# Four transformer layers with attention, routed experts and gated cross-attention

A Trainium2 kernel in raw Bass, and a series of changes to it. Each change is traced through the code, then its result is given.

The kernel loads its constants, then `layer0` runs one `nc.Fori` pass per batch: attention, top-8 routing over 64 experts, and a scatter of token numbers into the DRAM table `taken_d`. `experts` loads that table into `taken` and works through 32 expert pairs with a ring of two buffers: Pool gathers token rows, PE multiplies, ScalarE and VectorE finish, and SP moves weights and results. `layers1to3` again loops over the batches, gathers the expert rows and runs the three remaining layers on the same engines. Semaphores order the engines inside a pass. The context manager `zeroed(since)` ends a batch pass by clearing the semaphores declared from index `since` on and by an all-engine barrier.

## The inputs

The reference program's inputs, by name, type and shape:

~~~text
x: float32 [4, 512, 256]
ctx_1024: float32 [4, 512, 256]
mask_BxS2_if1: int32 [4, 512]
mask_BxS2_bk0: bool [4, 512]
g_xattn: float32 [4]
g_ffn: float32 [4]
L0_xattn_Wq: float32 [256, 256]
L0_xattn_bq: float32 [256]
L0_xattn_Wk: float32 [256, 256]
L0_xattn_bk: float32 [256]
L0_xattn_Wv: float32 [256, 256]
L0_xattn_bv: float32 [256]
L0_xattn_Wo: float32 [256, 256]
L0_xattn_bo: float32 [256]
L0_ffn_gate_w: float32 [64, 256]
L0_ffn_w_gate: float32 [64, 192, 256]
L0_ffn_w_up: float32 [64, 192, 256]
L0_ffn_w_down: float32 [64, 256, 192]
L1_xattn_igate_w: float32 [4, 768]
L1_xattn_igate_b: float32 [4]
L1_xattn_fgate_w: float32 [4, 768]
L1_xattn_fgate_b: float32 [4]
L1_xattn_out_w: float32 [256]
L1_ffn_w_router: float32 [256]
L1_ffn_W1: float32 [256, 1024]
L1_ffn_b1: float32 [1024]
L1_ffn_W2: float32 [1024, 256]
L1_ffn_b2: float32 [256]
L2_xattn_ln_g: float32 [256]
L2_xattn_ln_b: float32 [256]
L2_xattn_cln_g: float32 [256]
L2_xattn_cln_b: float32 [256]
L2_xattn_Wq: float32 [256, 1024]
L2_xattn_Wkv: float32 [256, 128]
L2_xattn_Wo: float32 [1024, 256]
L2_xattn_Wff1: float32 [256, 2048]
L2_xattn_Wff2: float32 [1024, 256]
L2_ffn_Wp1: float32 [256, 128]
L2_ffn_bp1: float32 [128]
L2_ffn_Wp2: float32 [128, 8]
L2_ffn_bp2: float32 [8]
L2_ffn_W1: float32 [8, 256, 512]
L2_ffn_b1: float32 [8, 512]
L2_ffn_W2: float32 [8, 512, 256]
L2_ffn_b2: float32 [8, 256]
L2_ffn_Wo: float32 [256, 256]
L2_ffn_bo: float32 [256]
L3_xattn_g1: float32 [256]
L3_xattn_b1: float32 [256]
L3_xattn_g2: float32 [256]
L3_xattn_b2: float32 [256]
L3_xattn_Wq: float32 [256, 1024]
L3_xattn_Wkv: float32 [256, 2048]
L3_xattn_Wout: float32 [1024, 256]
L3_ffn_weight: float32 [256, 256]
L3_ffn_bias: float32 [256]
~~~

## The kernel

This version passes the check below. Parts that the changes do not touch are left out, as marked.

~~~python
from contextlib import ExitStack, contextmanager
import concourse.bass as bass
import numpy as np
from concourse import mybir
F32 = mybir.dt.float32
BF16 = mybir.dt.bfloat16
I32 = mybir.dt.int32
U32 = mybir.dt.uint32
ALU = mybir.AluOpType
ACT = mybir.ActivationFunctionType
AX = mybir.AxisListType
P = 128
B, S, D = 4, 512, 256
NT = S // P
DC = D // P
TOK = B * S
BANK = 512
LN_EPS = 1e-5
H0, DK0 = 16, 16
HPAD = 32
QUADS = H0 * HPAD // P
E, TOPK, CAP, INTER = 64, 8, 64, 192
PAIRS = E // 2
IH = INTER // 2
SLOTS = E * CAP
# ... lines 26 to 28 left out
KEEP = S // 2
H2, DH2 = 16, 64
INNER = H2 * DH2
HP = H2 // 2
FF2 = 4 * D
FFC = FF2 // P
NAV, E2, FE2 = 128, 8, 512
FEC = FE2 // P
KEYS3 = 2 * S
QMAX = 127.0
ROUND = 12582912.0
RSQRT_BITS, RSQRT_STEPS = 1597463007.0, 3
# ... lines 41 to 43 left out
    def __init__(self, eng, sem):
        self.eng, self.sem, self.n = eng, sem, 0
    def __call__(self, ins):
        self.n += 1
        ins.then_inc(self.sem, 1)
        self.eng.wait_ge(self.sem, self.n)
# ... lines 50 to 67 left out
def attention(nc, sem, name, ps, ident, heads, groups, nk, q_of, k_of, v_of, rows, mask, bufs, out,
# ... lines 69 to 73 left out
    np_ = len(probs)
    per = NT * heads
    steps = groups * per
    scores_ready = sem(name + "_scores_ready")
    least_ready = sem(name + "_least_ready")
    exp_ready = sem(name + "_exp_ready")
    probs_ready = sem(name + "_probs_ready")
    turned = sem(name + "_turned")
    turned_kept = sem(name + "_turned_kept")
    av_ready = sem(name + "_av_ready")
# ... lines 84 to 87 left out
    def where(n):
        g, r = divmod(n, per)
        return g, r // heads, r % heads
    def scores(n):
        return ps[:, (n % ring) * banks:(n % ring + 1) * banks, :].rearrange("p b k -> p (b k)")
    before = {}
    first_jobs = []
    if jobs:
        first_jobs = jobs(0)
        for g in range(1, groups):
            for i, job in enumerate(jobs(g)):
                before.setdefault((g - 1) * per + 1 + i, []).append(job)
    count = [0]
    def tensor(pe):
        done = [0]
        def project(job):
            if done[0]:
                pe.wait_ge(jobs_kept, done[0])
            job[0]().then_inc(jobs_ready, 1)
            done[0] += 1
        def score(n):
            g, qt, s = where(n)
            if jobs and n % per == 0:
                pe.wait_ge(jobs_kept, len(first_jobs) * (g + 1))
            if n >= ring:
# ... lines 113 to 117 left out
        def turn(n):
            pe.wait_ge(probs_ready, n + 1)
            for kb in range(banks):
                m = n * banks + kb
                if m >= 2:
                    pe.wait_ge(turned_kept, m - 1)
                for c in range(4):
                    kc = kb * 4 + c
                    last = nc.tensor.transpose(ps[:, 4 + m % 2, c * P:(c + 1) * P],
                                               probs[n % np_][:, kc * P:(kc + 1) * P], ident)
                last.then_inc(turned, 1)
        def values(g):
            pe.wait_ge(turned_kept, (g + 1) * per * banks)
            if g:
                pe.wait_ge(av_kept, g)
            for kc in range(nk):
                for s in range(heads):
                    last = nc.tensor.matmul(ps[rows * s:rows * (s + 1), 6, :], v_of(g, s, kc),
                                            pt[:, s, kc, :], start=kc == 0, stop=kc == nk - 1)
            last.then_inc(av_ready, 1)
        if prep:
            prep(pe)
        for job in first_jobs:
            project(job)
        for n in range(min(lead, steps)):
            score(n)
        for n in range(steps):
            if n + lead < steps:
                score(n + lead)
            turn(n)
            for job in before.get(n, []):
                project(job)
            if n % per == 0 and n:
                values(n // per - 1)
        values(groups - 1)
    def vector(v):
        done = [0]
        def keep_job(job):
            v.wait_ge(jobs_ready, done[0] + 1)
            job[1]().then_inc(jobs_kept, 1)
            done[0] += 1
        def find(n):
            v.wait_ge(scores_ready, n + 1)
            x = scores(n)
            if mask is None:
                nc.vector.tensor_reduce(least[:, n % 8:n % 8 + 1], x, AX.X, ALU.min).then_inc(least_ready, 1)
            else:
                nc.vector.tensor_tensor_reduce(out=x, in0=x, in1=mask, scale=1.0, scalar=FMAX, op0=add,
                                               op1=ALU.min, accum_out=least[:, n % 8:n % 8 + 1])\
                    .then_inc(least_ready, 1)
        def divide(n):
            v.wait_ge(exp_ready, n + 1)
            nc.vector.reciprocal(recip[:, n % 8:n % 8 + 1], sums[:, n % 8:n % 8 + 1]).then_inc(recip_ready, 1)
            v.wait_ge(recip_ready, n + 1)
            p = probs[n % np_]
            nc.vector.tensor_scalar(p, p, recip[:, n % 8:n % 8 + 1], None, mult).then_inc(probs_ready, 1)
        def keep_values(g):
            v.wait_ge(av_ready, g + 1)
            nc.vector.tensor_copy(out[:, g, :], ps[:, 6, :]).then_inc(av_kept, 1)
        for job in first_jobs:
            keep_job(job)
        for n in range(steps + 1):
            if n < steps:
                find(n)
            if n:
                divide(n - 1)
            for job in before.get(n - 2, []):
                keep_job(job)
            if n % per == 3 and n > per:
                keep_values(n // per - 1)
        keep_values(groups - 1)
    def scalar(act):
        def exponent(n):
            act.wait_ge(least_ready, n + 1)
            if n >= np_:
                act.wait_ge(turned, (n - np_ + 1) * banks)
            nc.scalar.activation(probs[n % np_], scores(n), ACT.Exp, bias=least[:, n % 8:n % 8 + 1],
                                 scale=-1.0, accum_out=sums[:, n % 8:n % 8 + 1]).then_inc(exp_ready, 1)
        def keep_turned(n):
            g, qt, s = where(n)
            if n % per == 0 and g:
                act.wait_ge(av_ready, g)
            for kb in range(banks):
                m = n * banks + kb
                act.wait_ge(turned, m + 1)
                nc.scalar.activation(pt[:, s, kb * 4:kb * 4 + 4, qt * P:(qt + 1) * P],
                                     ps[:, 4 + m % 2, :].rearrange("p (c q) -> p c q", c=4),
# ... lines 205 to 211 left out
def program(nc, a, out):
    ctx = ExitStack()
    with ctx:
        every = []
        def sem(name):
            s = ctx.enter_context(nc.semaphore(name))
            every.append(s)
            return s
        def keep(name, shape, dt=F32):
            return ctx.enter_context(nc.sbuf_tensor(name, shape, dt))
        @contextmanager
        def zeroed(since):
            yield
            nc.sync.sem_clear(range(every[since].num, every[-1].num + 1))
            nc.all_engine_barrier()
        x1_d = nc.dram_tensor("x1_scratch", [B, P, NT, D], F32, kind="Internal").ap()
        rows_d = nc.dram_tensor("normed_rows", [TOK + P, D], F32, kind="Internal").ap()
        taken_d = nc.dram_tensor("slot_token", [SLOTS, 1], U32, kind="Internal").ap()
        y_d = nc.dram_tensor("expert_rows", [SLOTS, D], F32, kind="Internal").ap()
        ps = ctx.enter_context(nc.psum_tensor("ps", [P, 8, BANK], F32))
# ... lines 232 to 255 left out
        with nc.sbuf_tensor("zero_rows", [P, D], F32) as zero_rows, \
                nc.sbuf_tensor("no_token", [P, PAIRS], U32) as no_token, nc.Block() as block:
            @block.sync
            def _(sp):
                sp.dma_start(consts[:, :, :], a["consts"]).then_inc(consts_in, 16)
                sp.dma_start(gates[:, :], a["gates"].partition_broadcast(P)).then_inc(consts_in, 16)
                sp.dma_start(vec[:, :, :], a["vec"].partition_broadcast(P)).then_inc(consts_in, 16)
                sp.wait_ge(fill_ready, 2)
                sp.dma_start(rows_d[TOK:TOK + P, :], zero_rows[:, :]).then_inc(fill_out, 16)
                sp.dma_start(taken_d.rearrange("(p n) o -> p (n o)", p=P), no_token[:, :]).then_inc(fill_out, 16)
                sp.wait_ge(fill_out, 32)
                sp.wait_ge(consts_in, 48)
            @block.vector
            def _(v):
                nc.vector.memset(zero_rows[:, :], 0.0).then_inc(fill_ready, 1)
                nc.vector.memset(no_token[:, :], TOK).then_inc(fill_ready, 1)
            @block.scalar
            def _(act):
                act.wait_ge(consts_in, 48)
                nc.scalar.activation(gates[:, :], gates[:, :], ACT.Tanh).then_inc(gates_ready, 1)
                act.wait_ge(gates_ready, 1)
        layer0(nc, a, ctx, sem, every, zeroed, locals())
        experts(nc, a, sem, locals())
        layers1to3(nc, a, sem, every, zeroed, locals(), out)
def layer0(nc, a, ctx_, sem, every, zeroed, G):
    ps, ident, upper, ones, keyrow = G["ps"], G["ident"], G["upper"], G["ones"], G["keyrow"]
# ... lines 282 to 285 left out
    with ExitStack() as ctx:
        def keep(name, shape, dt=F32):
            return ctx.enter_context(nc.sbuf_tensor(name, shape, dt))
# ... lines 289 to 312 left out
        before = keep("before", [P, NT + 1, E])
        m8 = keep("m8", [P, NT, TOPK])
        e8 = keep("e8", [P, NT, TOPK])
        k8 = keep("k8", [P, NT, TOPK])
        w8 = keep("w8", [P, NT, TOPK])
        off8 = keep("off8", [P, NT, TOPK])
        place8 = keep("place8", [P, NT, TOPK], U32)
        negm = keep("negm", [P, NT])
        s8 = keep("s8", [P, NT])
        r8 = keep("r8", [P, NT])
        junk = keep("junk0", [P, NT * TOPK, E])
        token_f = keep("token_f", [P, NT])
        token_i = keep("token_i", [P, NT], U32)
        w_in = sem("w0_in")
        before_zero = sem("before_zero")
        with nc.Block() as block:
            @block.sync
            def _(sp):
                for dst, n in ((wq, "L0_wq"), (wk, "L0_wk"), (wv, "L0_wv"), (wo, "L0_wo"), (wgate, "L0_gate")):
                    sp.dma_start(dst[:, :, :], a[n]).then_inc(w_in, 16)
                sp.dma_start(bqk[:, :, :], a["L0_bqk"]).then_inc(w_in, 16)
                sp.dma_start(bv[:, :], a["L0_bv"].partition_broadcast(P)).then_inc(w_in, 16)
                sp.dma_start(block16[:, :], a["block16"]).then_inc(w_in, 16)
                sp.dma_start(token_f[:, :], a["token"]).then_inc(w_in, 16)
                sp.wait_ge(w_in, 9 * 16)
            @block.vector
            def _(v):
                nc.vector.memset(before[:, 0, :], 0.0).then_inc(before_zero, 1)
                v.wait_ge(before_zero, 1)
        scattered = sem("scattered")
        since = len(every)
        x_in, ctxT_in, mask_in = sem("x0_in"), sem("ctxT0_in"), sem("mask0_in")
        order = sem("dve_order0")
        mask_ready = sem("mask0_ready")
        xn_ready = sem("xn0_ready")
        turned = sem("xn0_turned")
        xnT_ready = sem("xnT0_ready")
        prep_ready = sem("prep0_ready")
        prep_kept = sem("prep0_kept")
        out_ready = sem("out0_ready")
        rows_out = sem("rows0_out")
        logits_ready = sem("logits_ready")
        chosen = sem("chosen")
        exps = sem("exps0")
        before_ready = sem("before_ready")
        pos_ready = sem("pos_ready")
        placed = sem("placed")
        NPREP = 2 * DC + NT
        with nc.Fori(0, B) as b, zeroed(since), nc.Block() as block:
            def q_of(g, s, qt):
                return qT[:, (4 * g + s) // 8, qt * P:(qt + 1) * P]
            def k_of(g, s, kb):
                return kH[:, 4 * g + s, :]
            def v_of(g, s, kc):
                h = 4 * g + s
                return vh[:, kc, h * HPAD:(h + 1) * HPAD]
            att = attention(nc, sem, "a0", ps, ident, 4, QUADS, NT, q_of, k_of, v_of, HPAD, mask_add[:, :],
                            (probs, sums, recip, least, pt), oT)
            @block.sync
            def _(sp):
                sp.dma_start(xb[:, :, :], a["x"][b]).then_inc(x_in, 16)
                sp.dma_start(ctxT[:, :, :], a["ctxT"][b]).then_inc(ctxT_in, 16)
                sp.dma_start(mask_i[:, :], a["mask0"][b].partition_broadcast(P)).then_inc(mask_in, 16)
                sp.wait_ge(xn_ready, 2)
                sp.dma_start(x1_d[b], xb[:, :, :]).then_inc(rows_out, 16)
                sp.dma_start(rows_d[0:TOK, :].rearrange("(b t p) d -> b p t d", b=B, t=NT)[b],
                             xn[:, :, :]).then_inc(rows_out, 16)
                sp.wait_ge(rows_out, 32)
            @block.tensor
            def _(pe):
                def turn(k):
                    pe.wait_ge(xn_ready, k + 1)
                    for c in range(DC):
                        for t in range(NT):
                            last = nc.tensor.transpose(ps[:, c, t * P:(t + 1) * P],
                                                       xn[:, t, c * P:(c + 1) * P], ident)
                        last.then_inc(turned, 1)
                def prep(i, dst, pairs):
                    if i >= 4:
# ... lines 392 to 426 left out
                last.then_inc(pos_ready, 1)
            @block.scalar
            def _(act):
                def keep_turned(k):
                    for c in range(DC):
                        act.wait_ge(turned, k * DC + c + 1)
                        nc.scalar.activation(xnT[:, c, :], ps[:, c, :], ACT.Copy).then_inc(xnT_ready, 1)
                keep_turned(0)
                att[2](act)
                keep_turned(1)
                act.wait_ge(chosen, 1)
                for t in range(NT):
                    nc.scalar.activation(ex[:, t, :], lg[:, t, :], ACT.Exp, bias=negm[:, t:t + 1])
                    last = nc.scalar.activation(e8[:, t, :], m8[:, t, :], ACT.Exp, bias=negm[:, t:t + 1],
                                                accum_out=s8[:, t:t + 1])
                last.then_inc(exps, 1)
            @block.vector
            def _(v):
# ... lines 445 to 511 left out
                for t in range(NT):
                    for k in range(TOPK):
                        last = nc.vector.scalar_tensor_tensor(out=junk[:, t * TOPK + k, :], in0=key[:, t, :], scalar=k8[:, t, k:k + 1],
                                                              in1=ex[:, t, :], op0=ALU.is_equal, op1=mult,
                                                              accum_out=w8[:, t, k:k + 1])
                link(last)
                nc.vector.tensor_copy(weight8[:, bass.ds(b * NT, NT), :], w8[:, :, :])
                nc.vector.tensor_scalar(slot8[:, bass.ds(b * NT, NT), :], k8[:, :, :], -1.0, 0.0, add, ALU.max)
                link(nc.vector.tensor_scalar(off8[:, :, :], k8[:, :, :], 0.0, float(2 * SLOTS), ALU.is_equal, mult))
                nc.vector.scalar_tensor_tensor(out=place8[:, :, :], in0=k8[:, :, :], scalar=-1.0, in1=off8[:, :, :],
                                               op0=add, op1=add).then_inc(placed, 1)
                nc.vector.tensor_copy(token_i[:, :], token_f[:, :]).then_inc(placed, 1)
                v.wait_ge(placed, 2)
                link(nc.vector.tensor_scalar(token_f[:, :], token_f[:, :], float(S), None, add))
            @block.gpsimd
            def _(pool):
                pool.wait_ge(placed, 2)
                for t in range(NT):
                    for k in range(TOPK):
                        nc.gpsimd.indirect_dma_start(
                            taken_d[:, :], bass.IndirectOffsetOnAxis(place8[:, t, k:k + 1], 0), token_i[:, t:t + 1], None,
                            bounds_check=SLOTS - 1, oob_is_err=False).then_inc(scattered, 16)
                pool.wait_ge(scattered, (b + 1) * (NT * TOPK * 16))
def experts(nc, a, sem, G):
    ps, ident, taken, rows_d, taken_d, y_d = (G[k] for k in ("ps", "ident", "taken", "rows_d", "taken_d", "y_d"))
    RING = 2
    with ExitStack() as ctx:
        def keep(name, shape, dt=F32):
            return [ctx.enter_context(nc.sbuf_tensor(f"{name}_{i}", shape, dt)) for i in range(RING)]
        wgu = keep("wgu", [P, 2, DC, 2, INTER])
        wd = keep("wd", [IH, 2, 2, D])
        column = keep("column", [P, 1], U32)
        xg = keep("xg", [P, D])
        xgT = keep("xgT", [P, DC, P])
        silu = keep("silu", [IH, 4 * CAP])
        hT = keep("hT", [IH, 2, 2, CAP])
        y = keep("y", [P, D])
        taken_in = sem("taken_in")
        w_in = [sem(f"we_in_{i}") for i in range(RING)]
        column_ready = [sem(f"column_ready_{i}") for i in range(RING)]
        rows_in = [sem(f"xg_in_{i}") for i in range(RING)]
        turned = [sem(f"xg_turned_{i}") for i in range(RING)]
        xgT_ready = [sem(f"xgT_ready_{i}") for i in range(RING)]
        gu_ready = [sem(f"gu_ready_{i}") for i in range(RING)]
# ... lines 556 to 560 left out
        N = PAIRS // RING
        with nc.Block() as block:
            @block.sync
            def _(sp):
                sp.dma_start(taken[:, :], taken_d.rearrange("(p n) o -> p (n o)", p=P)).then_inc(taken_in, 16)
                for i in range(RING):
                    sp.dma_start(wgu[i][:, :, :, :, :], a["L0_wgu"][i]).then_inc(w_in[i], 16)
                    sp.dma_start(wd[i][:, :, :, :], a["L0_wd"][i]).then_inc(w_in[i], 16)
                y_rows = y_d.rearrange("(p r n) h -> r n p h", p=P, r=N)
                with sp.Fori(0, N - 1) as r:
                    for i in range(RING):
                        sp.wait_ge(y_ready[i], r + 1)
                        sp.dma_start(wgu[i][:, :, :, :, :], a["L0_wgu"][(r + 1) * RING + i]).then_inc(w_in[i], 16)
                        sp.dma_start(wd[i][:, :, :, :], a["L0_wd"][(r + 1) * RING + i]).then_inc(w_in[i], 16)
                        sp.wait_ge(y_kept[i], r + 1)
                        sp.dma_start(y_rows[r, i], y[i][:, :]).then_inc(y_out[i], 16)
                for i in range(RING):
                    sp.wait_ge(y_kept[i], N)
                    sp.dma_start(y_rows[N - 1, i], y[i][:, :]).then_inc(y_out[i], 16)
                for i in range(RING):
                    sp.wait_ge(y_out[i], 16 * N)
            @block.gpsimd
            def _(pool):
                pool.wait_ge(taken_in, 16)
                def gather(done, i, at):
                    nc.gpsimd.tensor_copy(column[i][:, :], taken[:, bass.ds(at, 1)]).then_inc(column_ready[i], 1)
                    pool.wait_ge(taken_in, 16)
                    pool.wait_ge(column_ready[i], done)
                    nc.gpsimd.indirect_dma_start(xg[i][:, :], None, rows_d[:, :], bass.IndirectOffsetOnAxis(column[i][:, :], 0),
                                                 bounds_check=TOK + P - 1, oob_is_err=False).then_inc(rows_in[i], 16)
                for i in range(RING):
                    gather(1, i, i)
                with pool.Fori(2, N + 1) as done:
                    for i in range(RING):
                        at = pool.snap((done - 1) * RING + i)
                        pool.wait_ge(turned[i], done - 1)
                        gather(done, i, at)
            @block.tensor
            def _(pe):
                def turn(r, i):
                    pe.wait_ge(rows_in[i], 16 * r + 16)
                    for c in range(DC):
                        last = nc.tensor.transpose(ps[:, i, c * P:(c + 1) * P], xg[i][:, c * P:(c + 1) * P], ident)
                    last.then_inc(turned[i], 1)
                def up(r, i):
                    pe.wait_ge(w_in[i], 32 * r + 32)
                    pe.wait_ge(xgT_ready[i], r + 1)
                    for k in range(2):
                        for e in range(2):
                            for j in range(2):
                                col = ((k * 2 + e) * 2 + j) * CAP
                                for c in range(DC):
                                    last = nc.tensor.matmul(ps[0:IH, 2 + i, col:col + CAP],
                                                            wgu[i][:, k, c, e, j * IH:(j + 1) * IH],
                                                            xgT[i][:, c, e * CAP:(e + 1) * CAP],
                                                            start=c == 0, stop=c == DC - 1)
                    last.then_inc(gu_ready[i], 1)
                def down(r, i):
                    pe.wait_ge(hT_ready[i], r + 1)
                    for j in range(2):
                        for e in range(2):
                            last = nc.tensor.matmul(ps[e * CAP:(e + 1) * CAP, 4 + i, 0:D], hT[i][:, e, j, :],
                                                    wd[i][:, j, e, :], start=j == 0, stop=j == 1)
                    last.then_inc(y_ready[i], 1)
                def step(r):
                    for i in range(RING):
                        turn(r, i)
                    for i in range(RING):
                        up(r, i)
                    for i in range(RING):
                        down(r, i)
                step(0)
                with pe.Fori(1, N) as r:
                    for i in range(RING):
                        pe.wait_ge(y_kept[i], r)
                    step(r)
            @block.scalar
            def _(act):
                with act.Fori(0, N) as r:
                    for i in range(RING):
                        act.wait_ge(turned[i], r + 1)
                        nc.scalar.activation(xgT[i][:, :, :], ps[:, i, 0:D].rearrange("p (c s) -> p c s", c=DC),
                                             ACT.Copy).then_inc(xgT_ready[i], 1)
                    for i in range(RING):
                        act.wait_ge(gu_ready[i], r + 1)
                        nc.scalar.activation(silu[i][:, :], ps[0:IH, 2 + i, 0:4 * CAP], ACT.Silu).then_inc(silu_ready[i], 1)
            @block.vector
            def _(v):
                def hidden(r, i):
                    v.wait_ge(silu_ready[i], r + 1)
                    nc.vector.tensor_tensor(hT[i][:, :, :, :].rearrange("p e j c -> p (e j c)"), silu[i][:, :],
                                            ps[0:IH, 2 + i, 4 * CAP:8 * CAP], mult).then_inc(hT_ready[i], 1)
                def rows(r, i):
                    v.wait_ge(y_ready[i], r + 1)
                    nc.vector.tensor_copy(y[i][:, :], ps[:, 4 + i, 0:D]).then_inc(y_kept[i], 1)
                for i in range(RING):
                    hidden(0, i)
                for i in range(RING):
                    rows(0, i)
                with v.Fori(1, N) as r:
                    for i in range(RING):
                        hidden(r, i)
                    for i in range(RING):
                        v.wait_ge(y_out[i], 16 * r)
                        rows(r, i)
def layers1to3(nc, a, sem, every, zeroed, G, out):
# ... lines 667 to 670 left out
    with ExitStack() as ctx:
        def keep(name, shape, dt=F32):
            return ctx.enter_context(nc.sbuf_tensor(name, shape, dt))
# ... lines 674 to 705 left out
        def cut(start, *shape):
            n = int(np.prod(shape))
            names = "bcd"[:len(shape)]
            v = arena[:, start:start + n]
            return v.rearrange(f"p (b c) -> p b c", b=shape[0]), start + n
# ... lines 711 to 744 left out
            def _(sp):
                loads = [(gw1[:, :, :], "L1_gw"), (gb1[:, :], "L1_gb"), (minus1[:, :, :], "minus1"), (wr1[:, :, :], "L1_wr"),
                         (w11[:, :, :], "L1_w1"), (b11[:, :], "L1_b1"), (w21[:, :, :], "L1_w2"), (earlier[:, :], "earlier"),
                         (ln2[:, :, :], "L2_ln"), (ln3[:, :, :], "L3_ln"), (wp1[:, :, :], "L2_wp1"), (bp1[:, :], "L2_bp1"),
                         (wp2[:, :], "L2_wp2"), (bp2[:, :], "L2_bp2"), (wo2f[:, :, :], "L2_wof"), (w3_raw, "L3_w")]
                for dst, n in loads:
                    sp.dma_start(dst, a[n]).then_inc(const_in, 16)
                sp.wait_ge(const_in, 16 * len(loads))
            @block.vector
            def _(v):
                link = Chain(v, prepB)
                for i in range(2):
                    nc.vector.memset(kH[i][0][64:P, :], 0.0)
                    link(nc.vector.memset(kH[i][1][0:64, :], 0.0))
                v.wait_ge(const_in, 16 * 16)
                link(quantise(link, w3_raw, w3_q, 2, small[:, 0:2], small[:, 2:4], w3_q))
                for c in range(2):
                    last = nc.vector.tensor_scalar(w3_d[:, c, :], ident, small[:, 2 + c:3 + c], None, mult)
                link(last)
                v.wait_ge(prepB_mm, 1)
                for c in range(DC):
                    nc.vector.tensor_copy(wq3[:, c, :], ps[:, c, 0:D])
                link(nc.vector.tensor_copy(scale3[:, :], ps[:, 2, 0:D]))
            @block.tensor
            def _(pe):
                pe.wait_ge(prepB, 9)
                for c in range(DC):
                    for o in range(2):
                        nc.tensor.transpose(ps[:, c, o * P:(o + 1) * P], w3_q[:, o, c * P:(c + 1) * P], ident)
                for o in range(2):
                    last = nc.tensor.matmul(ps[:, 2, o * P:(o + 1) * P], ones, w3_d[:, o, :], start=True, stop=True)
                last.then_inc(prepB_mm, 1)
# ... lines 777 to 783 left out
        with nc.Fori(0, B) as b, zeroed(since), nc.Block() as block:
            turns = [0]
            def pe_turn(pe, src, k, extra=None):
                for c in range(DC):
                    for t in range(NT):
                        last = nc.tensor.transpose(ps[:, c, t * P:(t + 1) * P], src[:, t, c * P:(c + 1) * P], ident)
                    last.then_inc(turned, 1)
            qH = work[:, 0:H1 * S].rearrange("p (h s) -> p h s", h=H1)
            cT = [work[:, (H1 + 4 * i) * S:(H1 + 4 * i + 4) * S].rearrange("p (c s) -> p c s", c=NT) for i in range(2)]
# ... lines 793 to 847 left out
            def l1_scalar(act):
                act.wait_ge(L1["zeros1"], 1)
                for c in range(DC):
                    act.wait_ge(turned, c + 1)
                    for s in range(2):
                        r = slice(64 * s, 64 * s + 64)
# ... lines 854 to 862 left out
                for n in range(H1 * NT):
                    tc = n % NT
                    act.wait_ge(L1["e_ready"], n + 1)
                    nc.scalar.activation(eT[n % 4][:, tc * P:S], eT[n % 4][:, tc * P:S], ACT.Exp).then_inc(L1["d_ready"], 1)
            def l1_pool(pool):
                for n in range(H1 * NT):
                    tc = n % NT
                    pool.wait_ge(L1["d_ready"], n + 1)
                    d = eT[n % 4][:, tc * P:(tc + 1) * P]
                    nc.gpsimd.affine_select(out=d, in_=d, pattern=[[1, P]], compare_op=ALU.is_ge, fill=0.0, base=0,
                                            channel_multiplier=-1).then_inc(L1["dmask_ready"], 1)
# ... lines 874 to 940 left out
            F = {n: sem("F1_" + n) for n in ("score_ready", "col_ready", "sig_ready", "hid_ready", "hid_kept", "out_ready", "out_kept")}
# ... lines 942 to 965 left out
            def keep_turned(act, k, dst, at_):
                for c in range(DC):
                    act.wait_ge(turned, at_ + c + 1)
                    nc.scalar.activation(dst[:, c, :], ps[:, c, :], ACT.Copy).then_inc(xnT_ready, 1)
            def f1_scalar(act):
# ... lines 971 to 1008 left out
            A = {n: sem("A2_" + n) for n in ("k_ready", "kv_kept", "gate_ready", "silu_ready", "hT_ready", "out_ready")}
# ... lines 1010 to 1012 left out
                def product():
                    for c in range(DC):
                        last = nc.tensor.matmul(ps[:, 7, :], w[:, c, g * P:(g + 1) * P], xT[:, c, :], start=c == 0, stop=c == DC - 1)
                    return last
# ... lines 1017 to 1061 left out
            def l2_scalar(act):
                for c in range(DC):
                    act.wait_ge(turned, 4 + c + 1)
                    nc.scalar.activation(xnT[:, c, :], ps[:, c, :], ACT.Identity, bias=ln2[:, 1, c:c + 1],
                                         scale=ln2[:, 0, c:c + 1]).then_inc(xnT_ready, 1)
                for c in range(DC):
                    act.wait_ge(turned, 6 + c + 1)
                    nc.scalar.activation(ctxT[:, c, :], ps[:, c, :], ACT.Copy).then_inc(xnT_ready, 1)
                    nc.scalar.activation(cnT[:, c, :], ps[:, c, :], ACT.Identity, bias=ln2[:, 3, c:c + 1],
# ... lines 1071 to 1097 left out
            R = {n: sem("R2_" + n) for n in ("z_ready", "z_kept", "logit_ready", "picked", "we_in", "hid_ready", "hid_kept",
# ... lines 1099 to 1154 left out
            M = {n: sem("A3_" + n) for n in ("mask_ready", "out_ready")}
# ... lines 1156 to 1160 left out
                    def product():
                        for c in range(DC):
                            last = nc.tensor.matmul(ps[:, 7, :], wkx[:, c, cols], keysT[:, c, kb * BANK:(kb + 1) * BANK],
                                                    start=c == 0, stop=c == DC - 1)
                        return last
# ... lines 1166 to 1182 left out
            def prep3(pe):
                pe.wait_ge(arena3_in, 64)
                pe.wait_ge(xnT_ready, 18)
# ... lines 1186 to 1201 left out
            def l3_scalar(act):
                for c in range(DC):
                    act.wait_ge(turned, 10 + c + 1)
                    nc.scalar.activation(latT[:, c, :], ps[:, c, :], ACT.Identity, bias=ln3[:, 3, c:c + 1],
                                         scale=ln3[:, 2, c:c + 1]).then_inc(xnT_ready, 1)
# ... lines 1207 to 1210 left out
            def l3_vector(v, link):
                link(layernorm(nc, link, xb, xn, stats))
                layernorm(nc, link, xn, xn, stats).then_inc(xn_ready, 1)
                v.wait_ge(mask_in, 16)
                nc.vector.tensor_scalar(mask3[:, 0:S], mask_u8[:, :], 0.0, FMAX, ALU.is_equal, mult).then_inc(M["mask_ready"], 1)
                nc.vector.memset(mask3[:, S:KEYS3], 0.0).then_inc(M["mask_ready"], 1)
                v.wait_ge(M["mask_ready"], 2)
                att3[1](v)
# ... lines 1219 to 1223 left out
            Q = {n: sem("Q3_" + n) for n in ("out_ready", "x_ready")}
# ... lines 1225 to 1249 left out
            def _(sp):
                sp.dma_start(xb[:, :, :], x1_d[b]).then_inc(x_in, 16)
                sp.dma_start(ctxb[:, :, :], a["ctx"][b]).then_inc(ctx_in, 16)
                sp.dma_start(ctxT[:, :, :], a["ctxT"][b]).then_inc(ctx_in, 16)
                sp.dma_start(mask_u8[:, :], a["mask3"][b].partition_broadcast(P)).then_inc(mask_in, 16)
                for dst, n in ((wq2, "L2_wq"), (wk2, "L2_wk"), (wv2, "L2_wv"), (wo2, "L2_wo"), (wff1, "L2_wff1"), (wff2, "L2_wff2")):
                    sp.dma_start(dst, a[n]).then_inc(arena_in, 16)
                sp.wait_ge(xn_ready, 5)
                for dst, n in ((wqx, "L3_wq"), (wkx, "L3_wk"), (wvx, "L3_wv"), (wox, "L3_wo")):
                    sp.dma_start(dst, a[n]).then_inc(arena3_in, 16)
                sp.wait_ge(R["picked"], 1)
                e = sp.value_load(pick[0:1, 0:1], min_val=0, max_val=E2 - 1)
                for dst, n in ((we1, "L2_we1"), (we2, "L2_we2"), (be1[:, :], "L2_be1"), (be2[:, :], "L2_be2")):
                    sp.dma_start(dst, a[n][e]).then_inc(R["we_in"], 16)
                sp.wait_ge(Q["x_ready"], 1)
                sp.dma_start(out[b], xb[:, :, :]).then_inc(out_done, 16)
                sp.wait_ge(out_done, 16)
            @block.gpsimd
            def _(pool):
                nc.gpsimd.tensor_copy(idx8[:, :], slot8[:, bass.ds(b * NT, NT), :].rearrange("p t k -> p (t k)")).then_inc(idx_ready, 1)
                pool.wait_ge(idx_ready, 1)
                for t in range(NT):
                    if t >= 2:
                        pool.wait_ge(summed, t - 1)
                    for k in range(TOPK):
                        nc.gpsimd.indirect_dma_start(yg[t % 2][:, k, :], None, y_d[:, :],
                                                     bass.IndirectOffsetOnAxis(idx8[:, t * TOPK + k:t * TOPK + k + 1], 0),
                                                     bounds_check=SLOTS - 1, oob_is_err=False).then_inc(y_ins[t], 16)
                l1_pool(pool)
            @block.vector
            def _(v):
                link = Chain(v, order)
                link(nc.vector.tensor_copy(w8b[:, :, :], weight8[:, bass.ds(b * NT, NT), :]))
                v.wait_ge(x_in, 16)
                for t in range(NT):
                    v.wait_ge(y_ins[t], (b + 1) * (16 * TOPK))
                    o = tmp[:, t % 2, :]
                    link(nc.vector.tensor_scalar(o, yg[t % 2][:, 0, :], w8b[:, t, 0:1], None, mult))
                    for k in range(1, TOPK):
                        last = nc.vector.scalar_tensor_tensor(out=o, in0=yg[t % 2][:, k, :], scalar=w8b[:, t, k:k + 1], in1=o,
                                                              op0=mult, op1=add)
                        if k < TOPK - 1:
                            link(last)
                    last.then_inc(summed, 1)
                    v.wait_ge(summed, t + 1)
                    last = nc.vector.scalar_tensor_tensor(out=xb[:, t, :], in0=o, scalar=gates[:, 4:5], in1=xb[:, t, :],
                                                          op0=mult, op1=add)
                link(last)
                layernorm(nc, link, xb, xn, stats).then_inc(xn_ready, 1)
                l1_vector(v, link)
                f1_vector(v, link)
                l2_vector(v, link)
                r2_vector(v, link)
                l3_vector(v, link)
                q3_vector(v, link)
            @block.tensor
            def _(pe):
                l1_tensor(pe)
                f1_tensor(pe)
                l2_tensor(pe)
                r2_tensor(pe)
                l3_tensor(pe)
                q3_tensor(pe)
            @block.scalar
            def _(act):
                l1_scalar(act)
                f1_scalar(act)
                l2_scalar(act)
                r2_scalar(act)
                l3_scalar(act)
                keep_turned(act, 6, xqT, 12)
def kernel(**inputs):
    import numpy as _np
    import concourse.bacc as _bacc
    from concourse import mybir as _mybir
    from concourse.bass_utils import run_bass_kernel_spmd as _run
    i = {k: _np.asarray(v) for k, v in inputs.items()}
    def rows(w):
        return w.reshape(-1, P, w.shape[1]).transpose(1, 0, 2)
    def cols(v):
        return v.reshape(-1, P).T
    def tiles(x):
        return x.reshape(B, NT, P, D).transpose(0, 2, 1, 3)
    def heads_padded(w):
        z = _np.zeros((H0, HPAD) + w.shape[1:], w.dtype)
        z[:, :DK0] = w.reshape((H0, DK0) + w.shape[1:])
        return z.reshape((H0 * HPAD,) + w.shape[1:])
    consts = _np.zeros((P, 4, P), _np.float32)
    consts[:, 0] = _np.eye(P)
    consts[:, 1] = _np.triu(_np.ones((P, P)), 1)
    consts[:, 2] = 1
    e = _np.arange(E)
    consts[:, 3, :E] = (e % 2) * CAP * PAIRS + e // 2 + 1
    minus1 = _np.zeros((H1, H1, P), _np.float32)
    for h in range(H1):
        minus1[h, h] = -1
    gw1 = _np.zeros((3 * D, 36), _np.float32)
    gw1[:, 0:H1] = i["L1_xattn_igate_w"].T
    gw1[:, 32:36] = i["L1_xattn_fgate_w"].T
    gb1 = _np.zeros((36, 1), _np.float32)
    gb1[0:H1, 0] = i["L1_xattn_igate_b"]
    gb1[32:36, 0] = i["L1_xattn_fgate_b"]
    w_gate, w_up = (i["L0_ffn_" + n].reshape(PAIRS, 2, INTER, DC, P).transpose(0, 4, 3, 1, 2) for n in ("w_gate", "w_up"))
    wkv2, wkv3 = i["L2_xattn_Wkv"], i["L3_xattn_Wkv"]
    arrays = {
        "consts": consts,
        "gates": _np.concatenate([i["g_xattn"], i["g_ffn"]]),
        "vec": _np.stack([i["L0_xattn_bo"], i["L1_xattn_out_w"], i["L1_ffn_b2"], i["L2_ffn_bo"], i["L3_ffn_bias"]]),
        "block16": _np.repeat(_np.eye(P // DK0, dtype=_np.float32), DK0, axis=0),
        "token": _np.arange(S, dtype=_np.float32).reshape(NT, P).T,
        "minus1": minus1,
        "earlier": (_np.arange(7 * P)[None] < 3 * P + _np.arange(P)[:, None]).astype(_np.float32),
        "x": tiles(i["x"]),
        "ctx": tiles(i["ctx_1024"]),
        "ctxT": i["ctx_1024"].transpose(0, 2, 1).reshape(B, DC, P, S).transpose(0, 2, 1, 3),
        "mask0": i["mask_BxS2_if1"],
        "mask3": i["mask_BxS2_bk0"],
        "L0_wq": rows(i["L0_xattn_Wq"].T),
        "L0_wk": rows(i["L0_xattn_Wk"].T),
        "L0_wv": rows(heads_padded(i["L0_xattn_Wv"]).T),
        "L0_wo": rows(heads_padded(i["L0_xattn_Wo"].T)),
        "L0_bqk": _np.stack([cols(i["L0_xattn_bq"]), cols(i["L0_xattn_bk"])], axis=1),
        "L0_bv": heads_padded(i["L0_xattn_bv"]),
        "L0_gate": rows(i["L0_ffn_gate_w"].T),
        "L0_wgu": _np.stack([w_gate, w_up], axis=2),
        "L0_wd": i["L0_ffn_w_down"].reshape(PAIRS, 2, D, 2, IH).transpose(0, 4, 3, 1, 2),
        "L1_gw": rows(gw1),
        "L1_gb": gb1,
        "L1_wr": _np.repeat(cols(i["L1_ffn_w_router"])[:, :, None], P, axis=2),
        "L1_w1": rows(i["L1_ffn_W1"]),
        "L1_b1": cols(i["L1_ffn_b1"]),
        "L1_w2": rows(i["L1_ffn_W2"]),
        "L2_ln": _np.stack([cols(i["L2_xattn_" + n]) for n in ("ln_g", "ln_b", "cln_g", "cln_b")], axis=1),
        "L2_wq": rows(i["L2_xattn_Wq"]),
        "L2_wk": rows(_np.concatenate([wkv2[:, :DH2], wkv2[:, :DH2]], axis=1)),
        "L2_wv": rows(wkv2[:, DH2:]),
        "L2_wo": rows(i["L2_xattn_Wo"]),
        "L2_wff1": rows(i["L2_xattn_Wff1"]),
# ... lines 1388 to 1396 left out
        "L2_wof": rows(i["L2_ffn_Wo"]),
        "L3_ln": _np.stack([cols(i["L3_xattn_" + n]) for n in ("g1", "b1", "g2", "b2")], axis=1),
        "L3_wq": rows(i["L3_xattn_Wq"]),
        "L3_wk": rows(wkv3[:, :INNER]),
# ... lines 1401 to 1406 left out
    for name, arr in arrays.items():
        arr = _np.ascontiguousarray(arr)
        feed[f"in_{name}"] = arr
        aps[name] = nc.dram_tensor(f"in_{name}", arr.shape, _mybir.dt.from_np(arr.dtype), kind="ExternalInput").ap()
    out = nc.dram_tensor("out_0", (B, P, NT, D), F32, kind="ExternalOutput").ap()
# ... lines 1412 to 1415 left out
~~~

## The check

Each version is built for the chip and then run in the instruction-level simulator with its race detector on. The run must end, and the outputs must be finite and agree with the reference within bounds. A version can fail by a data race (a PSUM bank conflict among them), a semaphore race, a deadlock, NaN or inf, wrong values, a read of memory that it has not written, or a refusal by the build. The simulator fills memory that was never written with NaN and refuses most reads of bytes that still belong to an earlier tile.

## Change 1, to the kernel above

~~~diff
--- before.py
+++ after.py
@@ -582,19 +582,18 @@
             @block.gpsimd
             def _(pool):
                 pool.wait_ge(taken_in, 16)
-                def gather(done, i, at):
+                def gather(r, i, at):
                     nc.gpsimd.tensor_copy(column[i][:, :], taken[:, bass.ds(at, 1)]).then_inc(column_ready[i], 1)
-                    pool.wait_ge(taken_in, 16)
-                    pool.wait_ge(column_ready[i], done)
+                    pool.wait_ge(column_ready[i], r + 1)
                     nc.gpsimd.indirect_dma_start(xg[i][:, :], None, rows_d[:, :], bass.IndirectOffsetOnAxis(column[i][:, :], 0),
                                                  bounds_check=TOK + P - 1, oob_is_err=False).then_inc(rows_in[i], 16)
                 for i in range(RING):
-                    gather(1, i, i)
-                with pool.Fori(2, N + 1) as done:
+                    gather(0, i, i)
+                with pool.Fori(1, N) as r:
                     for i in range(RING):
-                        at = pool.snap((done - 1) * RING + i)
-                        pool.wait_ge(turned[i], done - 1)
-                        gather(done, i, at)
+                        at = pool.snap(r * RING + i)
+                        pool.wait_ge(turned[i], r)
+                        gather(r, i, at)
             @block.tensor
             def _(pe):
                 def turn(r, i):
~~~

The change renumbers the gather rounds in `experts` from zero, passing `r` in place of `done`, and drops the wait on `taken_in` inside `gather`. Two things are to be checked: whether the one wait on `taken_in` ahead of `gather` orders every read of `taken` after its load, and whether the `turned[i]` and `column_ready[i]` thresholds in round `r` match the increments made by then.

`taken` is filled in `experts` by one SP load with `.then_inc(taken_in, 16)`, so `taken_in` goes from 0 to 16 and stays there. The reader is `nc.gpsimd.tensor_copy(column[i][:, :], taken[:, bass.ds(at, 1)])`, and all 32 of these copies stand on Pool behind the opening `pool.wait_ge(taken_in, 16)`. The dropped wait asked for the same 16 a second time, and it stood after the copy. The one ahead orders every read.

`gather(0, i, i)` makes the first copy of each ring slot and waits for `column_ready[i]` at 1. `pool.Fori(1, N)` then makes 15 trips, `r` = 1 to 15. The copy in trip `r` is number `r + 1` on its slot, which is the value waited for, and `at` runs from 2 to 31, the last of 32 columns.

PE's `turn(r - 1, i)` waits for `rows_in[i]` at `16 * r` and adds increment number `r` to `turned[i]`. When `pool.wait_ge(turned[i], r)` is met, the earlier gather has finished with `column[i]` and the transposes with `xg[i]`, so both may be rewritten.

Verdict: it passes the check.

Result: the version passed the check.

## Change 2, on top of change 1

This one passes the check and is taken as given; a later change starts from it.

~~~diff
--- before.py
+++ after.py
@@ -531,7 +531,7 @@
                         nc.gpsimd.indirect_dma_start(
                             taken_d[:, :], bass.IndirectOffsetOnAxis(place8[:, t, k:k + 1], 0), token_i[:, t:t + 1], None,
                             bounds_check=SLOTS - 1, oob_is_err=False).then_inc(scattered, 16)
-                pool.wait_ge(scattered, (b + 1) * (NT * TOPK * 16))
+                pool.wait_ge(scattered, NT * TOPK * 16)
 def experts(nc, a, sem, G):
     ps, ident, taken, rows_d, taken_d, y_d = (G[k] for k in ("ps", "ident", "taken", "rows_d", "taken_d", "y_d"))
     RING = 2
@@ -1362,7 +1362,7 @@
         "ctx": tiles(i["ctx_1024"]),
         "ctxT": i["ctx_1024"].transpose(0, 2, 1).reshape(B, DC, P, S).transpose(0, 2, 1, 3),
         "mask0": i["mask_BxS2_if1"],
-        "mask3": i["mask_BxS2_bk0"],
+        "mask3": i["mask_BxS2_bk0"].view(_np.uint8),
         "L0_wq": rows(i["L0_xattn_Wq"].T),
         "L0_wk": rows(i["L0_xattn_Wk"].T),
         "L0_wv": rows(heads_padded(i["L0_xattn_Wv"]).T),
~~~

## Change 3, on top of change 2

~~~diff
--- before.py
+++ after.py
@@ -531,7 +531,7 @@
                         nc.gpsimd.indirect_dma_start(
                             taken_d[:, :], bass.IndirectOffsetOnAxis(place8[:, t, k:k + 1], 0), token_i[:, t:t + 1], None,
                             bounds_check=SLOTS - 1, oob_is_err=False).then_inc(scattered, 16)
-                pool.wait_ge(scattered, NT * TOPK * 16)
+                pool.wait_ge(scattered, (b + 1) * (NT * TOPK * 16))
 def experts(nc, a, sem, G):
     ps, ident, taken, rows_d, taken_d, y_d = (G[k] for k in ("ps", "ident", "taken", "rows_d", "taken_d", "y_d"))
     RING = 2
~~~

The change makes the final `scattered` wait in `layer0` grow with `b` again, in place of the constant `NT * TOPK * 16`. Two things are to be checked: whether `scattered` lies outside the range that `zeroed(since)` clears, so that its count accumulates over passes, and whether the wait holds each pass open until its scatters have finished with `place8` and `token_i`.

`scattered = sem("scattered")` stands directly above `since = len(every)`. The clear covers `range(every[since].num, every[-1].num + 1)`, whose first member is `x0_in`, the semaphore declared next. A pass queues `NT * TOPK` = 4 × 8 = 32 scatters, and each adds 16 as its data lands, 512 a pass. With no clear between, the count stands at 512, 1024, 1536 and 2048 after the four passes. `(b + 1) * (NT * TOPK * 16)` names these same four values for `b` = 0 to 3.

When Pool comes to the wait in pass `b`, only 32 × (b + 1) scatters have been queued in all. The threshold therefore needs the full 16 of every one of them, and no later scatter can fill in for one still moving. At that value each has read its offsets in `place8` and its source in `token_i`.

Vector writes those two tensors again only in the next pass, behind `nc.all_engine_barrier()`, which Pool joins after its wait. After pass 3 all 128 scatters are in `taken_d` before `experts` loads it.

Verdict: it passes the check.

Result: the version passed the check.

## Change 4, on top of change 1

~~~diff
--- before.py
+++ after.py
@@ -339,7 +339,6 @@
             def _(v):
                 nc.vector.memset(before[:, 0, :], 0.0).then_inc(before_zero, 1)
                 v.wait_ge(before_zero, 1)
-        scattered = sem("scattered")
         since = len(every)
         x_in, ctxT_in, mask_in = sem("x0_in"), sem("ctxT0_in"), sem("mask0_in")
         order = sem("dve_order0")
@@ -357,8 +356,9 @@
         before_ready = sem("before_ready")
         pos_ready = sem("pos_ready")
         placed = sem("placed")
+        scattered = sem("scattered")
         NPREP = 2 * DC + NT
-        with nc.Fori(0, B) as b, zeroed(since), nc.Block() as block:
+        with nc.Fori(0, B) as b, nc.Block() as block:
             def q_of(g, s, qt):
                 return qT[:, (4 * g + s) // 8, qt * P:(qt + 1) * P]
             def k_of(g, s, kb):
@@ -1362,7 +1362,7 @@
         "ctx": tiles(i["ctx_1024"]),
         "ctxT": i["ctx_1024"].transpose(0, 2, 1).reshape(B, DC, P, S).transpose(0, 2, 1, 3),
         "mask0": i["mask_BxS2_if1"],
-        "mask3": i["mask_BxS2_bk0"],
+        "mask3": i["mask_BxS2_bk0"].view(_np.uint8),
         "L0_wq": rows(i["L0_xattn_Wq"].T),
         "L0_wk": rows(i["L0_xattn_Wk"].T),
         "L0_wv": rows(heads_padded(i["L0_xattn_Wv"]).T),
~~~

The change declares `scattered` after `since`, removes `zeroed(since)` from the batch loop of `layer0`, and passes `mask3` as a `uint8` view. Two things are to be checked: whether the `mask3` view keeps the bytes and shape that `mask_u8` receives, and whether each fixed-count wait in that loop, such as those on `xn_ready` and `placed`, is met only by its own pass's increments.

`a["mask3"][b]` goes to `mask_u8` by `sp.dma_start`, and a DMA issued from SP cannot cast, so the host array has one-byte elements. A `uint8` view of it keeps shape and bytes, and the load is unaffected.

`ctxT_in` is declared after `since`, and one load per pass adds 16 to it. In the version it starts from, `zeroed(since)` clears it every pass, so no wait in the loop can ask for more than 16. Without the clear it still holds 16 when the second pass begins. PE's key projection, which multiplies `wk` by `ctxT`, finds its wait met by the first pass's load. It reads `ctxT` before the second pass's `sp.dma_start(ctxT[:, :, :], a["ctxT"][b])` has landed. No semaphore orders that write against the read, which is a data race on `ctxT`.

`xn_ready` and `placed` also stay at 2, so their waits are stale as well. SP's stores behind `sp.wait_ge(xn_ready, 2)` come after the `ctxT` load in its order, and Vector rewrites `place8` only near the end of its pass. Both come later than the race on `ctxT`. The loads that add to `x_in` and `mask_in` lose their ordering in the same way.

Verdict: it fails with a data race.

Result: the version failed with a data race.

~~~text
RaceCondition: Single-core race (core 0)
WRITE(ctxT) without proper synchronization with prior op READ(ctxT) which is PE instruction #451, but this WRITE is only synchronized with PE instructions through #448. The current op is SDMA packets on HWDGE queue of SP (qSPDynamicHW) engines 0,1,2,3,4,5,6,7,8,9,10,11,12,13,14,15 (#20 on engine 0).
Prior Instruction I-153 :  PE Matmult out=[dt.float32@ps_set+1536:[[4096, 128], [1, 512]]] in=[dt.float32@ctxT_set:[[1024, 128], [1, 512]], dt.float32@wk0_set+128:[[512, 128], [1, 128]]] start_tensor_calc=True stop_tensor_calc=False tile_size=(128, 128) tile_position=(0, 0) 
[cut]
~~~
